# PSUM bank tags split by role, a strided channel-to-partition layout with one-DMA factor loads, and a split of the first group's row combinations

A Trainium2 kernel in Tile, reviewed for correctness before it was run.

## The reference

~~~python
import numpy as np
import jax
import jax.numpy as jnp
def _softmax(x, axis=-1):
    return jax.nn.softmax(x, axis=axis)
def _gelu(x):
    return jax.nn.gelu(x, approximate=True)
def _silu(x):
    return jax.nn.silu(x)
def _sigmoid(x):
    return jax.nn.sigmoid(x)
def _layernorm(x, axis=-1, eps=1e-05):
    m = jnp.mean(x, axis=axis, keepdims=True)
    v = jnp.var(x, axis=axis, keepdims=True)
    return (x - m) / jnp.sqrt(v + eps)
def _scatter_add(tgt, idx, src, axis=0):
    return tgt.at[idx].add(src)
def _segment_sum(src, seg, n):
    return jax.ops.segment_sum(src, seg, n)
kernel_name = 'mk_xattn_ffn_d1_seqx_r2_b63e39'
def setup_inputs(seed: int=0):
    np.random.seed(seed)
    _w = jnp.asarray
    def _rec_inputs():
        import jax
        import jax.numpy as jnp
        _rk = jax.random.key(seed)
        x = -0.000125 + 0.9999 * jax.random.normal(jax.random.fold_in(_rk, 1), (8, 1024, 1024), jnp.float32)
        _lenS = 1024 - jax.random.randint(jax.random.fold_in(_rk, 7), (8,), 0, max(1, 1024 // 4) + 1, jnp.int32)
        _lenS2 = 64 - jax.random.randint(jax.random.fold_in(_rk, 8), (8,), 0, max(1, 64 // 4) + 1, jnp.int32)
        _ctx_2048P = jax.random.normal(jax.random.fold_in(_rk, 11), (8, 16, 1024), jnp.float32)
        _ctx_2048c = jax.random.dirichlet(jax.random.fold_in(_rk, 511), 0.3 * jnp.ones((16,), jnp.float32), (8, 64))
        _ctx_2048t = jnp.einsum('bsk,bkd->bsd', _ctx_2048c, _ctx_2048P)
        _ctx_2048t = _ctx_2048t * jax.lax.rsqrt(jnp.mean(jnp.square(_ctx_2048t)) + 1e-12) * 0.953939
        ctx_2048 = -0.000514642 + 1.00011 * (_ctx_2048t + 0.3 * jax.random.normal(jax.random.fold_in(_rk, 611), (8, 64, 1024), jnp.float32))
        _validS = jnp.arange(1024)[None, :] < _lenS[:, None]
        _validS2 = jnp.arange(64)[None, :] < _lenS2[:, None]
        _causal = jnp.tril(jnp.ones((1024, 1024), dtype=bool))
        mask_BxS2_bk0 = jnp.logical_not(jnp.broadcast_to(_validS2[:, :], (8, 64)))
        return (x, ctx_2048, mask_BxS2_bk0)
    x, ctx_2048, mask_BxS2_bk0 = _rec_inputs()
    def _L0_xattn_setup():
        import jax, jax.numpy as jnp
        import numpy as np
        key = jax.random.key(seed)
        k1, k2, k3 = jax.random.split(key, 3)
        B, S, D, M = (8, 1024, 1024, 128)
        hidden_states = jax.random.normal(k1, (B, S, D), dtype=jnp.float32)
        memory_tokens = jax.random.normal(k2, (B, M, D), dtype=jnp.float32)
        memory_mask = jax.random.randint(k3, (B, M), 0, 2).astype(jnp.bool_)
        return {'hidden_states': hidden_states, 'memory_tokens': memory_tokens, 'memory_mask': memory_mask}
    _L0_xattn_all = _L0_xattn_setup()
    _L0_xattn_in = {k: v for k, v in _L0_xattn_all.items() if k in ()}
    del _L0_xattn_all
    def _L0_ffn_setup():
        import math
        import jax, jax.numpy as jnp
        import numpy as np
        DIM = 1024
        RANK = 8
        B, T = (4, 2048)
        def _orthogonal(key, n):
            a = jax.random.normal(key, (n, n), dtype=jnp.float32)
            q, r = jnp.linalg.qr(a)
            q = q * jnp.sign(jnp.diagonal(r))[None, :]
            return q
        key = jax.random.key(seed)
        kx, kf = jax.random.split(key)
        x = jax.random.normal(kx, (B, T, DIM), dtype=jnp.float32)
        fkeys = jax.random.split(kf, RANK)
        factors = jnp.stack([_orthogonal(fkeys[r], DIM) * (r + 1) ** (-0.5) for r in range(RANK)])
        bias = jnp.zeros((DIM,), dtype=jnp.float32)
        return {'x': x, 'factors': factors, 'bias': bias}
    _L0_ffn_all = _L0_ffn_setup()
    _L0_ffn_in = {k: v for k, v in _L0_ffn_all.items() if k in ('factors', 'bias')}
    del _L0_ffn_all
    return {'x': x, 'ctx_2048': ctx_2048, 'mask_BxS2_bk0': mask_BxS2_bk0, 'L0_ffn_factors': _L0_ffn_in['factors'], 'L0_ffn_bias': _L0_ffn_in['bias']}
def reference(x, ctx_2048, mask_BxS2_bk0, L0_ffn_factors, L0_ffn_bias):
    import jax
    import jax.numpy as jnp
    def _L0_xattn_ref(hidden_states, memory_tokens, memory_mask):
        import jax, jax.numpy as jnp
        import numpy as np
        B, S, D = hidden_states.shape
        scale = 1.0 / jnp.sqrt(jnp.asarray(D, hidden_states.dtype))
        scores = jnp.einsum('bsd,bmd->bsm', hidden_states, memory_tokens) * scale
        neg_inf = jnp.asarray(-1e+30, scores.dtype)
        scores = jnp.where(memory_mask[:, None, :], scores, neg_inf)
        attn = jax.nn.softmax(scores, axis=-1)
        readout = jnp.einsum('bsm,bmd->bsd', attn, memory_tokens)
        valid_b = jnp.any(memory_mask, axis=-1)
        out = jnp.where(valid_b[:, None, None], readout, jnp.zeros_like(readout))
        return out
    def _L0_ffn_ref(x, factors, bias):
        import math
        import jax, jax.numpy as jnp
        import numpy as np
        DIM = 1024
        RANK = 8
        B, T = (4, 2048)
        def _orthogonal(key, n):
            a = jax.random.normal(key, (n, n), dtype=jnp.float32)
            q, r = jnp.linalg.qr(a)
            q = q * jnp.sign(jnp.diagonal(r))[None, :]
            return q
        rank = factors.shape[0]
        mixed = jnp.einsum('btd,rde->bte', x, factors)
        mixed = mixed / math.sqrt(rank) + bias
        return mixed
    x = x + _L0_xattn_ref(_layernorm(x, axis=-1), ctx_2048, mask_BxS2_bk0)
    x = x + _L0_ffn_ref(_layernorm(x, axis=-1), L0_ffn_factors, L0_ffn_bias)
    return x
_drawn_inputs = setup_inputs
def setup_inputs(seed=0):
    import zlib
    import numpy as np
    out = dict(_drawn_inputs(seed))
    spreads = {'L0_ffn_bias': (0.0, 0.1)}
    factors = {}
    for name, (base, spread) in spreads.items():
        noise = np.random.default_rng([zlib.crc32(name.encode()), seed]).standard_normal(out[name].shape)
        drawn = base * np.exp(spread * noise) if base else spread * noise
        out[name] = jnp.asarray(drawn.astype(out[name].dtype))
    for name, factor in factors.items():
        out[name] = (out[name] * factor).astype(out[name].dtype)
    return out
~~~

## The kernel before

This version deadlocked:

~~~text
DeadlockException: Deadlock detected!
Tile s2_0_1_511 (needed by I-514, InstTensorTensor from kernel.py::269) is waiting for a slot of tag 's_2' of pool 'work' (bufs=1); all of that tag's slots are held by s2_0_0_457.
Tile sum_3_0_0_570 (needed by I-584, InstMatmult from kernel.py::318) is waiting for a slot of tag 'ps' of pool 'psum' (bufs=8); all of that tag's slots are held by sum_2_0_0_438, sum_2_0_1_439, sum_2_1_0_440, sum_2_1_1_441, yu_0_0_463, yu_0_1_517, yv_0_0_488, yv_0_1_549.
Tile f_3_2_613 (needed by I-614, InstDMACopy from kernel.py::311) is waiting for a slot of tag 'big' of pool 'big' (bufs=9); all of that tag's slots are held by f_2_3_533, f_3_0_574, f_3_1_588, f_3_4_579, f_3_5_593, hT_0_0_428, hT_0_1_469, xb_1_0_523, xb_1_1_528.
If the tiles on a line above must be live at the same time, raise bufs= for their tag or give some of them another tag.
  line 503, in kernel: with _tile.TileContext(nc) as tc:
~~~

~~~python
import math
from contextlib import ExitStack
import concourse.bass as bass
import concourse.tile as tile
from concourse import mybir
from concourse.bass import ts
from concourse.masks import make_identity
from concourse._compat import with_exitstack
F32 = mybir.dt.float32
AF = mybir.ActivationFunctionType
ALU = mybir.AluOpType
AX = mybir.AxisListType
EPS = 1e-5
NEG = 1e30
@with_exitstack
def kernel_body(
    ctx: ExitStack,
    tc: tile.TileContext,
    x: bass.AP,
    mem: bass.AP,
    mask: bass.AP,
    factors: bass.AP,
    bias: bass.AP,
    out: bass.AP,
):
    nc = tc.nc
    P = 128
    B, S, D = x.shape
    M = mem.shape[1]
    R = factors.shape[0]
    Q = 32
    NA = P // Q
    DA = D // NA
    NC = DA // Q
    KH = NC // 2
    H = D // 2
    G = 4 * P
    NG = B * S // G
    GPB = S // G
    ISR = 1.0 / math.sqrt(R)
    xf = x.flatten_outer_dims()
    of = out.flatten_outer_dims()
    ctx.enter_context(tc.manual_schedule())
    const = ctx.enter_context(tc.tile_pool(name="const", bufs=1))
    xpool = ctx.enter_context(tc.tile_pool(name="xpool", bufs=12))
    big = ctx.enter_context(tc.tile_pool(name="big", bufs=9))
    work = ctx.enter_context(tc.tile_pool(name="work", bufs=1))
    small = ctx.enter_context(tc.tile_pool(name="small", bufs=3))
    psum = ctx.enter_context(tc.tile_pool(name="psum", bufs=8, space=bass.MemoryType.PSUM))
    def bank(name: str):
        return psum.tile([P, 512], F32, tag="ps", name=name)
    def big_tile(shape, name: str):
        return big.tile(shape, F32, tag="big", name=name)
    ident = const.tile([P, P], F32, name="ident")
    make_identity(nc, ident)
    neghalf = const.tile([P, 4], F32, name="neghalf")
    nc.gpsimd.memset(neghalf, -0.5)
    mask_raw = const.tile([P, B, M], mask.dtype, name="mask_raw")
    maskf = const.tile([P, B, M], F32, name="maskf")
    valid = const.tile([P, B], F32, name="valid")
    bias_bc = const.tile([P, D], F32, name="bias_bc")
    st = {}
    def load_memory(b: int, eng):
        m = work.tile([P, D], F32, tag="mem", name=f"mem_{b}")
        eng.dma_start(m[:M], mem[b])
        eng.dma_start(m[M:], mem[b])
        st["mem", b] = m
    def centre_memory(b: int, eng):
        m = st["mem", b]
        mc = xpool.tile([P, D], F32, tag="x", name=f"memc_{b}")
        msum = small.tile([P, 1], F32, tag="msum", name=f"msum_{b}")
        nc.scalar.activation(mc[:M], m[:M], AF.Copy, accum_out=msum[:M])
        mneg = small.tile([P, 1], F32, tag="mneg", name=f"mneg_{b}")
        nc.gpsimd.tensor_scalar_mul(mneg[:M], msum[:M], -1.0 / D)
        nc.scalar.activation(mc[:M], m[:M], AF.Identity, bias=mneg[:M])
        mb = work.tile([P, M // Q, DA], F32, tag="memb", name=f"memb_{b}")
        for a in range(NA):
            for g in range(M // Q):
                eng.dma_start(mb[ts(a, Q), g, :], mc[ts(g, Q), ts(a, DA)])
        st["memb", b] = mb
    def transpose_memory(b: int):
        mT = work.tile([P, NC, M], F32, tag="memT", name=f"memT_{b}")
        mb = st.pop(("memb", b)).rearrange("p g (c i) -> p g c i", i=Q)
        nc.vector.transpose(mT.rearrange("p c (g j) -> p g c j", j=Q), mb)
        st["memT", b] = mT
    def load_blocks(g: int, eng):
        for h in range(2):
            xb = big_tile([P, 8, DA], f"xb_{g}_{h}")
            t0 = g * G + h * 2 * P
            for a in range(NA):
                eng.dma_start(
                    xb[ts(a, Q)],
                    xf[t0 : t0 + 2 * P, ts(a, DA)].rearrange("(t j) d -> j t d", j=Q),
                )
            st["xb", g, h] = xb
    def load_rows(g: int, eng):
        for t in range(4):
            xt = xpool.tile([P, D], F32, tag="x", name=f"x_{g}_{t}")
            eng.dma_start(xt, xf[ts(4 * g + t, P), :])
            st["x", g, t] = xt
    def row_sums(g: int):
        s1 = small.tile([P, 4], F32, tag="s1", name=f"sum_{g}")
        junk = work.tile([P, D], F32, tag="junk", name=f"junk_{g}")
        for t in range(4):
            nc.scalar.activation(junk, st["x", g, t], AF.Copy, accum_out=s1[:, t : t + 1])
        nmean = small.tile([P, 4], F32, tag="nmean", name=f"nmean_{g}")
        nc.gpsimd.tensor_scalar_mul(nmean, s1, -1.0 / D)
        st["nmean", g] = nmean
    def row_squares(g: int):
        nmean = st.pop(("nmean", g))
        ss = small.tile([P, 4], F32, tag="ss", name=f"ss_{g}")
        junk = work.tile([P, D], F32, tag="junk", name=f"junk2_{g}")
        for t in range(4):
            nc.scalar.activation(
                junk, st["x", g, t], AF.Square, bias=nmean[:, t : t + 1], accum_out=ss[:, t : t + 1]
            )
        rs = small.tile([P, 4], F32, tag="rs", name=f"rs_{g}")
        nc.gpsimd.tensor_scalar_add(rs, ss, D * EPS)
        nc.gpsimd.tensor_tensor(rs, rs, neghalf, ALU.pow)
        st["rs", g] = rs
    def transpose_blocks(g: int, h: int):
        xb = st["xb", g, h]
        flat = xb.rearrange("p t d -> p (t d)")
        nc.vector.transpose(flat, flat)
    def scores(g: int):
        mT = st["memT", g // GPB]
        ps = bank(f"scT_{g}")
        for c in range(NC):
            for h in range(2):
                nc.tensor.matmul(
                    ps[ts(h, M), : 2 * P].rearrange("p (t j) -> p t j", j=Q),
                    mT[:, c, :],
                    st["xb", g, h][:, :, ts(c, Q)],
                    start=(c == 0),
                    stop=(c == NC - 1),
                )
        scT = work.tile([P, 2 * P], F32, tag="scT", name=f"scTs_{g}")
        nc.scalar.copy(scT, ps[:, : 2 * P])
        st.pop(("xb", g, 0)), st.pop(("xb", g, 1))
        st["scT", g] = scT
    def scores_back(g: int):
        scT = st.pop(("scT", g))
        ps = bank(f"sc_{g}")
        for q in range(2):
            nc.tensor.transpose(ps[:, ts(q, P)], scT[:, ts(q, P)], ident)
        st["sc", g] = ps
    def softmax(g: int):
        b = g // GPB
        sc = st.pop(("sc", g))[:, : 2 * P].rearrange("p (q h m) -> p q h m", q=2, h=2)
        rs = st.pop(("rs", g)).rearrange("p (h q) -> p q h", h=2)
        s = work.tile([P, 2, 2, M], F32, tag="sm", name=f"sm_{g}")
        nc.vector.tensor_tensor(
            s, sc, rs.unsqueeze(3).broadcast_to([P, 2, 2, M]), ALU.mult
        )
        s4 = s.rearrange("p q h m -> p (q h) m")
        nc.vector.tensor_tensor(
            s4, s4, maskf[:, b, :].unsqueeze(1).broadcast_to([P, 4, M]), ALU.add
        )
        nmax = small.tile([P, 4], F32, tag="nmax", name=f"nmax_{g}")
        nc.vector.tensor_reduce(nmax, s4, AX.X, ALU.max, negate=True)
        e = work.tile([P, 4, M], F32, tag="e", name=f"e_{g}")
        den = small.tile([P, 4], F32, tag="den", name=f"den_{g}")
        for k in range(4):
            nc.scalar.activation(
                e[:, k], s4[:, k], AF.Exp, bias=nmax[:, k : k + 1], accum_out=den[:, k : k + 1]
            )
        st["e", g], st["den", g] = e, den
    def weights_back(g: int):
        b = g // GPB
        e = st.pop(("e", g)).rearrange("p k m -> p (k m)")
        rden = small.tile([P, 4], F32, tag="rden", name=f"rden_{g}")
        nc.vector.reciprocal(rden, st.pop(("den", g)))
        st["rden", g] = rden
        ps = bank(f"eTp_{g}")
        for q in range(2):
            nc.tensor.transpose(ps[:, ts(q, P)], e[:, ts(q, P)], ident)
        eT = work.tile([P, 2, P], F32, tag="eT", name=f"eT_{g}")
        nc.scalar.mul(eT.rearrange("p q t -> p (q t)"), ps[:, : 2 * P], valid[:, b : b + 1])
        st["eT", g] = eT
    def read_out(g: int, q: int):
        m = st["mem", g // GPB]
        eT = st["eT", g]
        for n in range(2):
            for h in range(2):
                ps = bank(f"ro_{g}_{q}_{n}_{h}")
                nc.tensor.matmul(
                    ps, eT[ts(h, M), q, :], m[ts(h, M), ts(n, H)], start=True, stop=True
                )
                st["ro", g, q, n, h] = ps
    def residual(g: int, q: int):
        rden = st["rden", g]
        for n in range(2):
            for h in range(2):
                xt = st["x", g, 2 * h + q][:, ts(n, H)]
                k = 2 * q + h
                nc.vector.scalar_tensor_tensor(
                    xt, st.pop(("ro", g, q, n, h)), rden[:, k : k + 1], xt, ALU.mult, ALU.add
                )
    def norm_stats(g: int, q: int):
        mv = small.tile([P, 2, 2], F32, tag="mv", name=f"mv_{g}_{q}")
        for h in range(2):
            xt = st["x", g, 2 * h + q]
            stats = small.tile([P, 2, 6], F32, tag="stats", name=f"st_{g}_{q}_{h}")
            for n in range(2):
                nc.vector.bn_stats(stats[:, n, :], xt[:, ts(n, H)])
            nc.vector.bn_aggr(mv[:, h, :], stats)
        rstd = small.tile([P, 2], F32, tag="rstd", name=f"rstd_{g}_{q}")
        nc.gpsimd.tensor_scalar_add(rstd, mv[:, :, 1], EPS)
        nc.gpsimd.tensor_tensor(rstd, rstd, neghalf[:, :2], ALU.pow)
        nb = small.tile([P, 2], F32, tag="nb", name=f"nb_{g}_{q}")
        nc.gpsimd.tensor_tensor(nb, mv[:, :, 0], rstd, ALU.mult)
        nc.gpsimd.tensor_scalar_mul(nb, nb, -1.0)
        st["norm", g, q] = rstd, nb
    def normalize(g: int, q: int):
        rstd, nb = st.pop(("norm", g, q))
        h2 = big_tile([P, 2, D], f"h_{g}_{q}")
        for h in range(2):
            nc.scalar.activation(
                h2[:, h, :],
                st["x", g, 2 * h + q],
                AF.Identity,
                bias=nb[:, h : h + 1],
                scale=rstd[:, h : h + 1],
            )
        st["h", g, q] = h2
    def add_bias(g: int, q: int):
        for h in range(2):
            xt = st["x", g, 2 * h + q]
            nc.gpsimd.tensor_add(xt, xt, bias_bc)
    def relayout(g: int, q: int, eng):
        h2 = st.pop(("h", g, q))
        hb = big_tile([P, 2, 4, DA], f"hb_{g}_{q}")
        for t in range(4):
            for a in range(NA):
                eng.dma_start(hb[ts(a, Q), :, t, :], h2[ts(t, Q), :, ts(a, DA)])
        st["hb", g, q] = hb
    def transpose_rows(g: int, q: int):
        hb = st.pop(("hb", g, q))
        hT = big_tile([P, 2, NC, P], f"hT_{g}_{q}")
        for h in range(2):
            nc.vector.transpose(
                hT[:, h].rearrange("p c (t j) -> p t c j", j=Q),
                hb[:, h].rearrange("p t (c i) -> p t c i", i=Q),
            )
        st["hT", g, q] = hT
    def combine_rows(g: int, q: int, which=(1, 2, 4, 3)):
        hT = st["hT", g, q]
        a11, a12 = hT[:, 0, :KH], hT[:, 0, KH:]
        a21, a22 = hT[:, 1, :KH], hT[:, 1, KH:]
        if which[0] == 1:
            s1, s2, s4 = (
                work.tile([P, KH, P], F32, tag=f"s_{k}", name=f"s{k}_{g}_{q}") for k in (1, 2, 4)
            )
            st["ops", g, q] = {
                1: (a11, "b11"),
                5: (s1, "t1"),
                6: (s2, "t2"),
                3: (s4, "b22"),
                7: (a21, "t3"),
                2: (a12, "b21"),
                4: (a22, "t4"),
            }
            st["s", g, q] = s1, s2, s4
        s1, s2, s4 = st["s", g, q]
        for k in which:
            if k == 1:
                nc.vector.tensor_add(s1, a21, a22)
            if k == 2:
                nc.vector.tensor_sub(s2, s1, a11)
            if k == 4:
                nc.vector.tensor_sub(s4, a12, s2)
            if k == 3:
                nc.vector.tensor_sub(a21, a11, a21)
    wq = {}
    UNITS = [(1, "u", True), (5, "v", True), (6, "u", False), (3, "v", False),
             (7, "u", False), (2, "z", True), (4, "u", False)]
    GIVES = {1: (0, 0), 5: (1, 1), 6: (0, 1), 3: (0, 1), 7: (1, 1), 2: (0, 0), 4: (1, 0)}
    def product(g: int, q: int, u: int):
        p, key, first = UNITS[u]
        lhs, rhs = st["ops", g, q][p]
        if first:
            st["y", g, q, key] = bank(f"y{key}_{g}_{q}")
        ps = st["y", g, q, key]
        for c in range(KH):
            nc.tensor.matmul(
                ps,
                lhs[:, c, :],
                wq[rhs][:, c, :],
                start=(first and c == 0),
                stop=(c == KH - 1),
                skip_group_check=True,
            )
    def give(g: int, q: int, u: int):
        p, key, _ = UNITS[u]
        h, n = GIVES[p]
        xt = st["x", g, 2 * h + q][:, ts(n, H)]
        nc.vector.scalar_tensor_tensor(xt, st["y", g, q, key], ISR, xt, ALU.mult, ALU.add)
    def store(g: int, q: int, eng):
        for h in range(2):
            t = 2 * h + q
            eng.dma_start(of[ts(4 * g + t, P), :], st.pop(("x", g, t)))
    for key in ("b11", "t2", "b22", "b21", "t1", "t3", "t4"):
        wq[key] = const.tile([P, KH, H], F32, name=key)
    QUADS = [("b11", "t2"), ("b21", "b22")]
    NS = NC // 2
    def load_factor(step: int, r: int):
        f = big_tile([P, 2, D], f"f_{step}_{r}")
        for a in (0, 2, 1, 3):
            eng = nc.sync if a < 2 else nc.scalar
            d0 = a * DA + 2 * step * Q
            eng.dma_start(
                f[ts(a, Q)], factors[r, d0 : d0 + 2 * Q, :].rearrange("(c i) e -> i c e", i=Q)
            )
        return f
    def sum_on_pe(f, first: bool, last: bool, banks):
        for c in range(2):
            for n in range(2):
                nc.tensor.matmul(banks[c, n], ident, f[:, c, ts(n, H)], start=first, stop=last)
    def combine_factors(step: int):
        c = slice(2 * (step % 2), 2 * (step % 2) + 2)
        w = {key: tile[:, c, :] for key, tile in wq.items()}
        if step < 2:
            nc.vector.tensor_sub(w["t1"], w["t2"], w["b11"])
        else:
            nc.vector.tensor_sub(w["t3"], w["b22"], wq["t2"][:, c, :])
            nc.vector.tensor_sub(w["t2"], w["b22"], w["t1"])
            nc.vector.tensor_sub(w["t4"], w["b21"], w["t2"])
    nc.scalar.dma_start(
        mask_raw.rearrange("p b m -> p (b m)"),
        mask.rearrange("b m -> (b m)").partition_broadcast(P),
    )
    load_memory(0, nc.scalar)
    load_blocks(0, nc.sync)
    load_rows(0, nc.scalar)
    nc.scalar.dma_start(bias_bc, bias.partition_broadcast(P))
    nc.vector.tensor_copy(maskf, mask_raw)
    nc.vector.tensor_reduce(valid, maskf, AX.X, ALU.max)
    nc.vector.tensor_scalar(maskf, maskf, NEG, -NEG, ALU.mult, ALU.add)
    done = set()
    def unit(g: int, q: int, u: int):
        product(g, q, u)
        give(g, q, u)
        done.add((g, q, u))
    def beside(i: int, s: int):
        if (i, s) == (0, 0):
            centre_memory(0, nc.scalar)
            row_sums(0)
            transpose_blocks(0, 0)
            transpose_blocks(0, 1)
        if (i, s) == (0, 1):
            transpose_memory(0)
            row_squares(0)
        if (i, s) == (0, 2):
            scores(0)
        if (i, s) == (0, 3):
            scores_back(0)
            softmax(0)
        if (i, s) == (1, 0):
            weights_back(0)
            read_out(0, 0)
            residual(0, 0)
        if (i, s) == (1, 1):
            norm_stats(0, 0)
            read_out(0, 1)
            normalize(0, 0)
            relayout(0, 0, nc.sync)
            residual(0, 1)
        if (i, s) == (1, 2):
            norm_stats(0, 1)
            normalize(0, 1)
            add_bias(0, 0)
            relayout(0, 1, nc.scalar)
        if (i, s) == (1, 3):
            transpose_rows(0, 0)
            add_bias(0, 1)
        if (i, s) == (2, 0):
            combine_rows(0, 0)
            unit(0, 0, 0)
            transpose_rows(0, 1)
        if (i, s) == (2, 1):
            unit(0, 0, 1)
        if (i, s) == (2, 2):
            combine_rows(0, 1)
            unit(0, 1, 0)
            load_blocks(1, nc.sync)
        if (i, s) == (2, 3):
            unit(0, 1, 1)
            load_rows(1, nc.scalar)
        if (i, s) == (3, 1):
            transpose_blocks(1, 0)
            row_sums(1)
        if (i, s) == (3, 2):
            transpose_blocks(1, 1)
            row_squares(1)
    for step in range(NS):
        left, right = (wq[key][:, 2 * (step % 2) : 2 * (step % 2) + 2, :] for key in QUADS[step // 2])
        sums = {(c, n): bank(f"sum_{step}_{c}_{n}") for c in range(2) for n in range(2)}
        first = None
        for s in range(4):
            f = load_factor(step, s)
            fp = load_factor(step, 4 + s)
            sum_on_pe(fp, s == 0, s == 3, sums)
            if s == 0:
                first = f
            else:
                for n, w in enumerate((left, right)):
                    nc.vector.tensor_add(w, (first if s == 1 else f)[:, :, ts(n, H)], f[:, :, ts(n, H)] if s == 1 else w)
            beside(step, s)
        for n, w in enumerate((left, right)):
            for c in range(2):
                nc.vector.tensor_add(w[:, c, :], sums[c, n], w[:, c, :])
        combine_factors(step)
    for g in range(NG):
        n, m = g + 1, g + 2
        more, most = n < NG, m < NG
        bn = n // GPB
        if g > 0:
            store(g - 1, 1, nc.sync)
        if most:
            load_blocks(m, nc.sync)
            load_rows(m, nc.sync)
        for k in range(14):
            q, u = divmod(k, 7)
            if (g, q, u) not in done:
                product(g, q, u)
            if k == 0:
                if g > 0:
                    combine_rows(g, 0, (4, 3))
                if more:
                    scores(n)
            if k == 1:
                if g > 0:
                    transpose_rows(g, 1)
                if more:
                    scores_back(n)
            if k == 2 and more:
                softmax(n)
            if k == 3:
                if more:
                    weights_back(n)
                if g > 0:
                    combine_rows(g, 1, (1, 2))
            if k == 4:
                if more:
                    read_out(n, 0)
                if most:
                    row_sums(m)
                if g > 0:
                    combine_rows(g, 1, (4, 3))
                    add_bias(g, 1)
            if k == 5 and more:
                residual(n, 0)
            if k == 6 and more:
                norm_stats(n, 0)
                read_out(n, 1)
            if k == 7:
                store(g, 0, nc.sync)
                if more:
                    normalize(n, 0)
                    relayout(n, 0, nc.sync)
                    residual(n, 1)
                if m % GPB == 0 and most:
                    load_memory(m // GPB, nc.sync)
            if k == 8 and more:
                norm_stats(n, 1)
                add_bias(n, 0)
                normalize(n, 1)
                relayout(n, 1, nc.sync)
            if k == 9 and most:
                transpose_blocks(m, 0)
                row_squares(m)
                if m % GPB == 0:
                    centre_memory(m // GPB, nc.sync)
            if k == 10 and most:
                transpose_blocks(m, 1)
            if k == 12 and more:
                transpose_rows(n, 0)
            if k == 13:
                if more:
                    combine_rows(n, 0, (1, 2))
                if most and m % GPB == 0:
                    transpose_memory(m // GPB)
            if (g, q, u) not in done:
                give(g, q, u)
    store(NG - 1, 1, nc.sync)
_INS = ["x", "ctx_2048", "mask_BxS2_bk0", "L0_ffn_factors", "L0_ffn_bias"]
_OUTS = [((8, 1024, 1024), "float32")]
def kernel(**inputs):
    import numpy as _np
    import concourse.bacc as _bacc
    import concourse.tile as _tile
    from concourse import mybir as _mybir
    from concourse.bass_utils import run_bass_kernel_spmd as _run
    nc = _bacc.Bacc("TRN2", target_bir_lowering=False, num_devices=1)
    arrays, args = {}, []
    for name in _INS:
        a = _np.ascontiguousarray(inputs[name])
        arrays[f"in_{name}_dram"] = a
        args.append(nc.dram_tensor(f"in_{name}_dram", a.shape, _mybir.dt.from_np(a.dtype), kind="ExternalInput").ap())
    for i, (shape, dtype) in enumerate(_OUTS):
        dt = _mybir.dt.from_np(_np.dtype(dtype))
        args.append(nc.dram_tensor(f"out_{i}_dram", shape, dt, kind="ExternalOutput").ap())
    with _tile.TileContext(nc) as tc:
        kernel_body(tc, *args)
    r = _run(nc, [arrays], core_ids=[0])
    got = tuple(r.results[0][f"out_{i}_dram"] for i in range(len(_OUTS)))
    return got[0]
~~~

## The change

The kernel runs masked cross-attention and then a Winograd-style FFN, with the first token group's work interleaved into the factor-summing prologue. The change gives the long-lived `u` and `v` accumulators their own two-bank tags, lets prologue scratch borrow those tags through `spare`, and leaves four `ps` banks for factor sums and short-lived products. Channels are renumbered so that partition p, chunk c holds channel 8p+c. Each factor slice then becomes one contiguous 128-partition DMA, with the memory, x and h transposes reading the matching stride. The second row half of group 0 computes only `s1` in the prologue and its other combinations in the main loop.

~~~diff
--- before.py
+++ after.py
@@ -45,11 +45,15 @@
     xpool = ctx.enter_context(tc.tile_pool(name="xpool", bufs=12))
     big = ctx.enter_context(tc.tile_pool(name="big", bufs=9))
     work = ctx.enter_context(tc.tile_pool(name="work", bufs=1))
     small = ctx.enter_context(tc.tile_pool(name="small", bufs=3))
-    psum = ctx.enter_context(tc.tile_pool(name="psum", bufs=8, space=bass.MemoryType.PSUM))
-    def bank(name: str):
-        return psum.tile([P, 512], F32, tag="ps", name=name)
+    psum = ctx.enter_context(tc.tile_pool(name="psum", bufs=4, space=bass.MemoryType.PSUM))
+    spare = []
+    def bank(name: str, tag: str = "ps"):
+        if tag == "ps" and spare:
+            spare.append(spare.pop(0))
+            tag = spare[0]
+        return psum.tile([P, 512], F32, tag=tag, name=name, bufs=4 if tag == "ps" else 2)
     def big_tile(shape, name: str):
         return big.tile(shape, F32, tag="big", name=name)
     ident = const.tile([P, P], F32, name="ident")
     make_identity(nc, ident)
@@ -79,9 +83,9 @@
                 eng.dma_start(mb[ts(a, Q), g, :], mc[ts(g, Q), ts(a, DA)])
         st["memb", b] = mb
     def transpose_memory(b: int):
         mT = work.tile([P, NC, M], F32, tag="memT", name=f"memT_{b}")
-        mb = st.pop(("memb", b)).rearrange("p g (c i) -> p g c i", i=Q)
+        mb = st.pop(("memb", b)).rearrange("p g (i c) -> p g c i", i=Q)
         nc.vector.transpose(mT.rearrange("p c (g j) -> p g c j", j=Q), mb)
         st["memT", b] = mT
     def load_blocks(g: int, eng):
         for h in range(2):
@@ -119,19 +123,22 @@
         nc.gpsimd.tensor_tensor(rs, rs, neghalf, ALU.pow)
         st["rs", g] = rs
     def transpose_blocks(g: int, h: int):
         xb = st["xb", g, h]
-        flat = xb.rearrange("p t d -> p (t d)")
-        nc.vector.transpose(flat, flat)
+        xT = big_tile([P, NC, 8 * Q], f"xT_{g}_{h}")
+        nc.vector.transpose(
+            xT.rearrange("p c (t j) -> p t c j", j=Q), xb.rearrange("p t (i c) -> p t c i", i=Q)
+        )
+        st["xb", g, h] = xT
     def scores(g: int):
         mT = st["memT", g // GPB]
         ps = bank(f"scT_{g}")
         for c in range(NC):
             for h in range(2):
                 nc.tensor.matmul(
-                    ps[ts(h, M), : 2 * P].rearrange("p (t j) -> p t j", j=Q),
+                    ps[ts(h, M), : 2 * P],
                     mT[:, c, :],
-                    st["xb", g, h][:, :, ts(c, Q)],
+                    st["xb", g, h][:, c, :],
                     start=(c == 0),
                     stop=(c == NC - 1),
                 )
         scT = work.tile([P, 2 * P], F32, tag="scT", name=f"scTs_{g}")
@@ -239,9 +246,9 @@
         hT = big_tile([P, 2, NC, P], f"hT_{g}_{q}")
         for h in range(2):
             nc.vector.transpose(
                 hT[:, h].rearrange("p c (t j) -> p t c j", j=Q),
-                hb[:, h].rearrange("p t (c i) -> p t c i", i=Q),
+                hb[:, h].rearrange("p t (i c) -> p t c i", i=Q),
             )
         st["hT", g, q] = hT
     def combine_rows(g: int, q: int, which=(1, 2, 4, 3)):
         hT = st["hT", g, q]
@@ -278,9 +285,9 @@
     def product(g: int, q: int, u: int):
         p, key, first = UNITS[u]
         lhs, rhs = st["ops", g, q][p]
         if first:
-            st["y", g, q, key] = bank(f"y{key}_{g}_{q}")
+            st["y", g, q, key] = bank(f"y{key}_{g}_{q}", "ps" if key == "z" else key)
         ps = st["y", g, q, key]
         for c in range(KH):
             nc.tensor.matmul(
                 ps,
@@ -304,14 +311,11 @@
     QUADS = [("b11", "t2"), ("b21", "b22")]
     NS = NC // 2
     def load_factor(step: int, r: int):
         f = big_tile([P, 2, D], f"f_{step}_{r}")
-        for a in (0, 2, 1, 3):
-            eng = nc.sync if a < 2 else nc.scalar
-            d0 = a * DA + 2 * step * Q
-            eng.dma_start(
-                f[ts(a, Q)], factors[r, d0 : d0 + 2 * Q, :].rearrange("(c i) e -> i c e", i=Q)
-            )
+        nc.sync.dma_start(
+            f, factors[r].rearrange("(p c) e -> p c e", c=NC)[:, 2 * step : 2 * step + 2, :]
+        )
         return f
     def sum_on_pe(f, first: bool, last: bool, banks):
         for c in range(2):
             for n in range(2):
@@ -379,9 +383,9 @@
             transpose_rows(0, 1)
         if (i, s) == (2, 1):
             unit(0, 0, 1)
         if (i, s) == (2, 2):
-            combine_rows(0, 1)
+            combine_rows(0, 1, (1,))
             unit(0, 1, 0)
             load_blocks(1, nc.sync)
         if (i, s) == (2, 3):
             unit(0, 1, 1)
@@ -404,9 +408,11 @@
                 first = f
             else:
                 for n, w in enumerate((left, right)):
                     nc.vector.tensor_add(w, (first if s == 1 else f)[:, :, ts(n, H)], f[:, :, ts(n, H)] if s == 1 else w)
+            spare[:] = ["u", "v"]
             beside(step, s)
+            spare.clear()
         for n, w in enumerate((left, right)):
             for c in range(2):
                 nc.vector.tensor_add(w[:, c, :], sums[c, n], w[:, c, :])
         combine_factors(step)
@@ -444,10 +450,10 @@
                 if more:
                     read_out(n, 0)
                 if most:
                     row_sums(m)
+                combine_rows(g, 1, (4, 3) if g > 0 else (2, 4, 3))
                 if g > 0:
-                    combine_rows(g, 1, (4, 3))
                     add_bias(g, 1)
             if k == 5 and more:
                 residual(n, 0)
             if k == 6 and more:
~~~

## The check

The check is the build for the chip, then a run in the instruction-level simulator with its race detector on. The run must end, and the outputs must be finite and agree with the reference within bounds. The ways it can end:

A. it passes
B. a data race: two accesses to the same memory (SBUF, PSUM or DRAM) that nothing orders, a PSUM bank conflict among them
C. a semaphore race: a wait that different increments can meet, or an increment or clear that is not ordered with a wait and can change what the wait sees
D. deadlock or hang: instructions wait on each other for ever, whether the build finds the cycle, the simulator stops, or the run times out
E. NaN or inf turns up in an output or on the way
F. wrong values: finite, but they differ from the reference by more than the check allows
G. a read of memory that was never written or still holds another tile's data, or an access out of bounds
H. the build refuses the kernel: no space, an operand or instruction that the hardware rules do not allow, or a check of the builder such as low-precision accumulation
I. the chip stops the program with an error

## The review, before the run

**Slots of `s_1`, `s_2`, `s_4` (bufs=1).** This was the root of the reported deadlock: `s2_0_1` was written while `product(0,0,2)` still had to read `s2_0_0`.
- The prologue now runs `combine_rows(0, 1, (1,))`, which writes only `s1_0_1`. `s1_0_0` was last read by `unit(0,0,1)` at (2,1).
- The `s2_0_1` and `s4_0_1` objects are created there but first written at k=4 of g=0. `s2_0_0` was last read by the product at k=2 and `s4_0_0` by the product at k=3.
- For g>0, q=1 writes s1 and s2 at k=3 and s4 at k=4, each after the q=0 product that reads the slot.
- For the next group, s1 and s2 at k=13 follow the products at k=8 and k=9. s4 at k=0 follows k=10.

**PSUM capacity.** `ps` 4 + `u` 2 + `v` 2 = 8 banks, and each tile is exactly 2 KiB per partition.

**Prologue banks.**
- The four `sum_*` tiles fill `ps`. They are drained by `tensor_add(w[:, c, :], sums[c, n], ...)` before the next step allocates.
- `spare` restarts each s, so its tags run v, u, v, u, v. At (1,0), `eTp_0` takes v and the four `ro` tiles take u, v, u, v. `eTp_0` is freed by the ACT `mul`, which waits on no later PE work.
- (1,1) takes v, u, v, u after `residual(0, 0)`.
- From (2,0) to (2,3), `yu`/`yv` take all four `u`/`v` slots. No later `beside` call borrows a bank.

**Main-loop banks, the least trusted place.**
- At k=4, `read_out(n, 0)` takes all four `ps` slots. At k=5, `product(g,0,5)` wants a fifth for `yz`, and it precedes `residual(n, 0)` in the code.
- PE stalls there. DVE's queue up to the residual needs only `product(g,0,4)` and the `ro` matmuls, all earlier on PE. The residual frees a bank and no cycle forms. The old report shows engines advancing separately, with PE and DMA well past the blocked DVE instruction.
- At k=6, `read_out(n, 1)` needs four slots. The k=5 residual frees the `ro` banks and `give(g,0,5)` frees `yz`.
- `yu_{g}_1` at k=7 and `yu_{n}_0` at the next k=0 always find one of two slots free.

**`big` (9 slots, all 8 KiB).** The new `xT` tiles add to the pressure. The prologue peak is 7: two hT, two xb, `f_3_0`, `f_3_1`, `f_3_5`. The steady peak is 6.

**`x` (12 slots).** Three groups fill it. `memc` at k=9 uses one of the two slots freed by `store(g, 0)` at k=7.

**Layout.**
- The factor DMA puts channel 8p+c at partition p, chunk c.
- The row transpose reads column i*8+c of block a, which is a*256+i*8+c = 8(32a+i)+c, the same channel.
- `memb` and `xb` use the same `(i c)` split, so the scores contract matching channels.
- Chunks 0–3 form b11/B12 and chunks 4–7 form b21/b22, agreeing with `hT[:, h, :KH]` and `hT[:, h, KH:]`.
- `xT` is fully written (8 blocks × 32) and its column order t*32+j is the old score order.
- The transposes have three free dimensions per operand, as the outputs of the memory and row transposes had before.

**Accumulation.**
- u carries P1, +P6, +P7, +P4. v carries P5, +P3. z carries P2. The `GIVES` table yields the correct four quadrants.
- Each bank starts once with `start=True` and stays owned until its last `give`.
- The two score groups share a bank but occupy partitions 0–63 and 64–127, which are different quadrants. The Trainium skill's PSUM page makes such groups independent.

**Numerics.** The fully masked row gives uniform exponentials multiplied by `valid` = 0, which is finite and correct. `a21` is overwritten only after `s1` has read it.

**SBUF.** The total is about 211 KB of the roughly 208 KiB (212,992 bytes) usable. It is tight, depends on tile padding, and is unchanged from the version that reached scheduling.

**Ordering.** Tile generates the semaphores. The change adds no manual wait.

Chances: A 79%, B 2%, C 1%, D 7%, E 1%, F 4%, G 1%, H 4%, I 1%.

Forecast: A.

## The result

The version passed the check. It also gave the right result on a Trainium2 chip.

## Why

**The `s_2` slot.** The earlier try shows what fails here. Its report says `s2_0_1_511` waits for the one slot of `s_2`, held by `s2_0_0_457`.

In code order the waiter stood in `combine_rows(0, 1)` at (2, 2). The holder, `s2_0_0`, was written before it at (2, 0). The holder's last reader is `product(0, 0, 2)`, which runs in the main loop at g=0, k=2.

That product could not come earlier. On PE it follows the step 3 sums, and its `wq["t2"]` is finished only by `combine_factors(3)`. That work on DVE sits behind the blocked subtraction. So DVE waited for PE, and PE waited for DVE work further down DVE's own queue.

The new line `combine_rows(0, 1, (1,))` writes only `s1_0_1`. The previous `s_1` tile was last read at (2, 1) by `unit(0, 0, 1)`, whose only factor operand is `t1`, complete after step 1. The tiles `s2_0_1` and `s4_0_1` are named there but take slots at their first write, at g=0, k=4. By then `product(0, 0, 2)` (k=2) and `product(0, 0, 3)` (k=3) precede them.

- With `(1, 2)` in the prologue, the same cycle would return (not run).
- With the old `if g > 0:` guard kept around the k=4 call, the products at k=9 and k=10 would read `s2_0_1` and `s4_0_1` unwritten (not run).

**Prologue banks.** `ps` now has four slots, and `sum_{step}` fills all four until the end of its step. The scratch banks come from `spare[:] = ["u", "v"]`. The tightest use is (1, 0): `eTp_0`, then four `ro` tiles, in the order v, u, v, u, v. The fifth needs the slot of `eTp_0`, which the earlier `nc.scalar.mul` releases.

Without the `spare` line, `scT_0` at (0, 2) would ask for a fifth `ps` bank between the s=2 and s=3 sums on PE. The sums behind it could never finish (not run).

**`yz` in the main loop.** At k=4 `read_out(n, 0)` takes the four `ps` slots. At k=5 `product(g, 0, 5)`, the waiter, comes before `residual(n, 0)`, the holders' reader. The residual runs on DVE. What precedes it there needs `product(g, 0, 4)` and older PE work, and the `ro` matmuls also precede the waiter on PE. PE pauses and no cycle closes. A DVE instruction ahead of the residual that needed `yz` would close one (not run).

**Channel order.** The factor load `"(p c) e -> p c e"` puts channel 8p+c at partition p, chunk c. The transposes read `(i c)` within block a, so partition 32a+i, chunk c gets channel 256a+8i+c, the same number. Memory and x blocks use the same split, so the scores contract equal channels. Changing only the factor load, or only `memb`, would give finite wrong values (not run).

**Accumulators.** Each `yu` or `yv` tile is a whole bank, opened once by `start=(first and c == 0)`. No other group clears its bits before the last `give`. The intermediate `give` reads are ordered against the next `product` by Tile's tracking of the same tile.

**Not settled.** All hunks went in together. No run shows whether the tag split, the new layout or the out-of-place x transpose was needed once `s_2` was fixed. No timing is shown either. SBUF, about 210.6 KB by raw sizes, fits, as the pass shows.

## On a chip

The Trainium skill's "PSUM — Partial Sum Buffer" page says that has_written bits persist from earlier kernels and that wrong accumulation raises no error. In the code every accumulation group opens its bank region with `start` true on its first matmul, and the reported Trainium2 run gave the right result; nothing shown covers speed.

## The review in hindsight

The forecast was right. The step that decided it was following each `s_1`, `s_2` and `s_4` tile from first write to last reading product, and separating the `tile()` call from the first write: "objects are created there but first written at k=4 of g=0".

The bank count also held. It traced the pause of `product(g,0,5)` before `residual(n, 0)` and showed that nothing ahead of that residual on DVE needs `yz`. It used the old report, where PE and DMA had moved past the blocked DVE instruction, as support.

One real gap is in the account of the old deadlock. It says that `s2_0_1` "was written while `product(0,0,2)` still had to read `s2_0_0`". That holds for the code order; on DVE the write waited. The review also does not say why PE could not reach that product: it lies behind the step 3 sums, and `t2` is final only after `combine_factors(3)` on the blocked DVE queue. Tracing this would have shown that the `s_2` slot alone closes the cycle, apart from the other two lines of the report.

## What to carry to other kernels

When work is pulled forward into a prologue, list for each single-slot tag the last reader of the old tile and the first write of the new one, in code order. Under `tc.manual_schedule()`, if that reader depends on later work of the engine that makes the write, the slot alone closes a cycle, and delaying the first write past the reader opens it. When PSUM tags are split, count the banks at every allocation and check that whatever frees a full tag depends neither on the waiting instruction nor on work queued behind it on its engine. When channels are renumbered, work out one index formula for every operand of the contraction.
